# A change to a kernel

A Trainium2 kernel in Tile. Each change is traced through the code before it is run; then its result is given, and at the end why.

## The inputs

From the reference program:

~~~python
kernel_name = 'mk_gnn_ffn_d1_gnn_r16_7a6314'
~~~

The reference program's inputs, by name, type and shape:

~~~text
x: float32 [3125, 256]
src: int32 [103125]
dst: int32 [103125]
L0_gnn_W1: float32 [256, 256]
L0_gnn_b1: float32 [256]
L0_gnn_W2: float32 [256, 256]
L0_gnn_b2: float32 [256]
L0_gnn_prelu_a: float32 []
L0_ffn_gate_w: float32 [256, 8]
L0_ffn_gate_b: float32 [8]
L0_ffn_W1: float32 [8, 256, 512]
L0_ffn_b1: float32 [8, 512]
L0_ffn_W2: float32 [8, 512, 256]
L0_ffn_b2: float32 [8, 256]
~~~

## The kernel

This version passes the check below. Parts that the changes do not touch are left out, as marked.

~~~python
from contextlib import ExitStack
import concourse.bass as bass
import concourse.tile as tile
from concourse import mybir
from concourse.masks import make_identity
from concourse._compat import with_exitstack
F32 = mybir.dt.float32
FR = mybir.dt.float32r
BF = mybir.dt.bfloat16
I32 = mybir.dt.int32
AF = mybir.ActivationFunctionType
ALU = mybir.AluOpType
AX = mybir.AxisListType
PSUM = bass.MemoryType.PSUM
DRAM = bass.MemoryType.DRAM
P = 128
EPS = 1e-5
N = 3125
D = 256
NT = 25
NR = N - 24 * P
NE = 103125
WIN = 6446
CR = 101
# ... lines 25 to 32 stand in the diff
    ctx: ExitStack,
    tc: tile.TileContext,
    x: bass.AP,
    src: bass.AP,
    dst: bass.AP,
    gnn_W1: bass.AP,
    gnn_b1: bass.AP,
    gnn_W2: bass.AP,
    gnn_b2: bass.AP,
    prelu_a: bass.AP,
    gate_w: bass.AP,
    gate_b: bass.AP,
    ffn_W1: bass.AP,
    ffn_b1: bass.AP,
    ffn_W2: bass.AP,
    ffn_b2: bass.AP,
    out: bass.AP,
):
    nc = tc.nc
    N, D = x.shape
    NE = src.shape[0]
    E, _, H = ffn_W1.shape
    KD = D // P
    KH = H // P
    NT = -(-N // P)
    NP = NT * P
    NF = N // P
    REM = N - NF * P
    G = 8
    NG = -(-NE // (P * G))
    C = NG * G
    S = G * P
    EF = NE // C
    ER = NE - EF * C
    BIG = float(2 * S)
    PAD_KEY = NP * NP
    assert (NP + 1) * NP < 1 << 24 and 2 * S + 1 < NP and 0 < ER and EF == P - 1
    const = ctx.enter_context(tc.tile_pool(name="const", bufs=1))
    keep = ctx.enter_context(tc.tile_pool(name="keep", bufs=1))
    dram = ctx.enter_context(tc.tile_pool(name="dram", bufs=1, space=bass.MemoryType.DRAM))
    A = dram.tile([(NP + 1) * NP, 1], F32, name="A")
    A_rows = A.rearrange("(r c) o -> r (c o)", c=NP)
    def rows_of(t):
        return min(P, N - t * P)
    def bcast(ap, n):
        return bass.AP(tensor=ap.tensor, offset=ap.offset, ap=[[0, P], [1, n]])
    ident = const.tile([P, P], F32, name="ident")
    make_identity(nc, ident)
    eps = const.tile([P, 1], F32, name="eps")
    nc.vector.memset(eps, EPS)
    lnx = keep.tile([P, NT, D], F32, name="lnx")
    xw = keep.tile([P, NT, D + 1], F32, name="xw")
    acc = keep.tile([P, NT, D + 1], F32, name="acc")
    inv_h = keep.tile([P, NT], F32, name="inv_h")
    inv_n = keep.tile([P, NT], F32, name="inv_n")
    scat = ExitStack()
    sp = scat.enter_context(tc.tile_pool(name="sp", bufs=1))
    sw = scat.enter_context(tc.tile_pool(name="sw", bufs=3))
    xp = scat.enter_context(tc.tile_pool(name="xp", bufs=3))
    ps_row = scat.enter_context(tc.tile_pool(name="ps_row", bufs=2, space=bass.MemoryType.PSUM))
    ps_a = scat.enter_context(tc.tile_pool(name="ps_a", bufs=2, space=bass.MemoryType.PSUM))
    src_i = sp.tile([P, C], I32, name="src_i")
    dst_i = sp.tile([P, C], I32, name="dst_i")
    nc.vector.memset(src_i, 0)
    nc.vector.memset(dst_i, NP)
    for t_i, e in ((src_i, src), (dst_i, dst)):
        nc.sync.dma_start(t_i[0:EF, :], e[0 : EF * C].rearrange("(p c) -> p c", c=C))
        nc.sync.dma_start(t_i[EF:P, 0:ER], e[EF * C : NE].rearrange("(o c) -> o c", o=1))
    zero = sp.tile([P, NP], F32, name="zero")
    nc.gpsimd.memset(zero, 0.0)
    for t in range(NT):
        eng = nc.sync if t % 2 else nc.scalar
        eng.dma_start(A_rows[t * P : (t + 1) * P, :], zero)
    nc.sync.dma_start(A_rows[NP : NP + 1, :], zero[0:1, :])
    wT = []
    for i, W in enumerate((gnn_W1, gnn_W2)):
        w = sp.tile([P, KD, D], F32, name=f"gw{i}")
        nc.scalar.dma_start(w, W.rearrange("(c p) i -> p c i", p=P))
        pw = ps_a.tile([P, KD, D], F32, name="pw", tag="pa")
        for c in range(KD):
# ... lines 113 to 115 left out
        nc.scalar.copy(wt, pw)
        wT.append(wt)
    gb = []
    for i, b in enumerate((gnn_b1, gnn_b2)):
        t = const.tile([P, D], F32, name=f"gb{i}")
        nc.scalar.dma_start(t, bcast(b, D))
        gb.append(t)
# ... lines 123 to 136 left out
    nc.gpsimd.iota(spare_i, pattern=[[0, NG], [1, G]], base=PAD_KEY + 1, channel_multiplier=G)
# ... lines 138 to 143 left out
    nc.gpsimd.iota(m_i, pattern=[[1, LW]], base=-(S - P), channel_multiplier=-1)
# ... lines 145 to 161 left out
    def project(t, h, wt, work, psum):
# ... lines 163 to 166 left out
        nc.scalar.copy(hT, pt)
# ... lines 168 to 170 left out
        nc.scalar.copy(xw[:, t, 0:D], px)
    def load_rows(eng, o, t):
# ... lines 173 to 175 left out
        eng.dma_start(o[0:r, :], x[t * P : t * P + r, :])
# ... lines 177 to 182 left out
    def keys_row(g):
        pr = ps_row.tile([P, G, P], F32, name="pr")
        for c in range(G):
            nc.tensor.transpose(
                pr[:, c, :], key[:, g * G + c : g * G + c + 1].to_broadcast([P, P]), ident
            )
        return pr.rearrange("p c q -> p (c q)")
    before = []
    for g in range(NG):
# ... lines 192 to 207 left out
        for c in range(G):
# ... lines 209 to 223 left out
            now.append(d)
        before = now
    scat.close()
    last_scatters = before
    ffw = ctx.enter_context(tc.tile_pool(name="ffw", bufs=1))
    W1 = ffw.tile([P, E, KD, H], F32, name="W1")
    W2 = ffw.tile([P, E, KH, D], F32, name="W2")
# ... lines 231 to 236 left out
    ) as ps_p:
        TG = 4
        groups = [list(range(a, min(a + TG, NT))) for a in range(0, NT, TG)]
        def conv(layer):
            wd = D + 1 if layer == 0 else D
            for h in range(NT):
# ... lines 243 to 251 left out
                def turned(g):
# ... lines 253 to 255 left out
                    at = atp.tile([P, TG, P], F32, name="at")
                    nc.scalar.copy(at[:, : len(g), :], pt[:, : len(g), :])
# ... lines 258 to 286 left out
        for e in range(E):
            nc.scalar.dma_start(W1[:, e], ffn_W1[e].rearrange("(k p) h -> p k h", p=P))
            nc.scalar.dma_start(W2[:, e], ffn_W2[e].rearrange("(k p) d -> p k d", p=P))
# ... lines 290 to 298 left out
    wk = ctx.enter_context(tc.tile_pool(name="wk", bufs=3))
    blk = ctx.enter_context(tc.tile_pool(name="blk", bufs=2))
    ps_s = ctx.enter_context(tc.tile_pool(name="ps_s", bufs=2, space=bass.MemoryType.PSUM))
# ... lines 302 to 304 left out
    nc.gpsimd.iota(tri_i, pattern=[[-1, E], [1, E]], base=0, channel_multiplier=0)
# ... lines 306 to 308 left out
    def prepare(ts):
# ... lines 310 to 312 left out
        for j, t in enumerate(ts):
# ... lines 314 to 323 left out
            xf = wk.tile([P, D], F32, name="xf")
            layernorm(xf, acc[:, t, :D], wk)
            pt = ps_s.tile([P, KD, P], F32, name="pt2", tag="pss")
            for k in range(KD):
                nc.tensor.transpose(pt[:, k, :], xf[:, k * P : (k + 1) * P], ident)
            nc.scalar.copy(xfT[:, :, j, :], pt)
# ... lines 330 to 335 left out
        nc.vector.tensor_reduce(red[:, :n], lg, AX.X, ALU.max)
        nc.vector.tensor_tensor(lg, lg, red[:, :n, None].to_broadcast([P, n, E]), op=ALU.subtract)
        nc.scalar.activation(lg, lg, AF.Exp)
        nc.vector.tensor_reduce(red[:, :n], lg, AX.X, ALU.add)
        nc.vector.reciprocal(red[:, :n], red[:, :n])
        nc.vector.tensor_tensor(lg, lg, red[:, :n, None].to_broadcast([P, n, E]), op=ALU.mult)
        rank = blk.tile([P, TB, E], F32, name="rank")
        for j in range(n):
            p_f = logits[:, j, None, :].to_broadcast([P, E, E])
            p_e = logits[:, j, :, None].to_broadcast([P, E, E])
# ... lines 346 to 351 left out
            nc.vector.tensor_reduce(rank[:, j, :], gt, AX.X, ALU.add)
        cw = blk.tile([P, TB, E], F32, name="cw")
        nc.vector.scalar_tensor_tensor(cw[:, :n, :], rank[:, :n, :], 2.0, lg, op0=ALU.is_lt, op1=ALU.mult)
        for j, t in enumerate(ts):
            pc = ps_s.tile([E, P], F32, name="pc", tag="pss")
            nc.tensor.transpose(pc, cw[:, j, :], ident)
            cwT = wk.tile([E, P], F32, name="cwT")
            nc.scalar.copy(cwT, pc)
# ... lines 360 to 363 left out
    def experts(ts, xfT, cw):
        n = len(ts)
        w = n * P
        for e in range(E):
# ... lines 368 to 377 left out
            for j, t in enumerate(ts):
                py = ps_y.tile([P, D], F32, name="py")
                for f in range(KH):
                    nc.tensor.matmul(
                        py, hT[:, f, j * P : (j + 1) * P], W2[:, e, f, :],
# ... lines 383 to 402 left out
def _main(ctx, tc, nc, a, out, seen):
    def pool(name, bufs, side="left", **kw):
        return tc.tile_pool(name=name, bufs=bufs, side=side, **kw)
    def apart(now, before, why):
        for o in before:
            tc.declare_no_dep(now.ins, o.ins, reason=why)
        before.append(now)
# ... lines 410 to 413 left out
    AT = dram.tile([NT * P, NT * P], BF, name="AT")
    dn = dram.tile([NT * P], F32, name="dn")
    lnd = dram.tile([N, D], F32, name="lnd")
    LROWS = 7 * NT * P + SLOTS * P
# ... lines 418 to 436 left out
    nc.vector.tensor_copy(xH[:, :, D : D + 2], one[:, None, :].to_broadcast([P, NT, 2]))
    iw = s1.enter_context(pool("iw", 1))
    identb = iw.tile([P, P], BF, name="identb")
# ... lines 440 to 456 left out
    nc.gpsimd.iota(h0r, pattern=[[2, P]], base=0, channel_multiplier=0, allow_small_or_imprecise_dtypes=True)
    h0s = first.tile([CR, P], F32, name="h0s")
    nc.gpsimd.iota(h0s, pattern=[[1, P]], base=0, channel_multiplier=0, allow_small_or_imprecise_dtypes=True)
    off = first.tile([CR, 13], F32, name="off")
    nc.gpsimd.iota(off, pattern=[[-256, 13]], base=0, channel_multiplier=0, allow_small_or_imprecise_dtypes=True)
    h0 = iw.tile([P, 13, 2], F32, name="h0")
    nc.gpsimd.iota(h0, pattern=[[256, 13], [1, 2]], base=0, channel_multiplier=2,
                   allow_small_or_imprecise_dtypes=True)
    nc.gpsimd.iota(h0[:, 12, :], pattern=[[1, 2]], base=3072, channel_multiplier=1,
# ... lines 466 to 469 left out
    R = {}
    def find(b0, b1):
# ... lines 472 to 478 left out
        nc.vector.tensor_tensor(lt, pf[:, :, 0:64], h0[:, b0:b1, 0:1].to_broadcast([P, nb, 64]), op=ALU.is_lt)
        nc.vector.tensor_reduce(cnt[:, b0:b1], lt, AX.X, ALU.add)
# ... lines 481 to 484 left out
    def fetch(b):
        k, ng, base = batch_of(b)
# ... lines 487 to 498 left out
    def norm_a(c):
        xt = first.tile([P, 5, D], F32, name="xt", bufs=2)
        xts[c] = xt
        if c < 20:
            eng = nc.scalar if c % 10 else nc.sync
            eng.dma_start(xt, a["x"][c * P : (c + 5) * P].rearrange("(t p) d -> p t d", p=P))
# ... lines 505 to 515 left out
    def norm_b(c):
# ... lines 517 to 522 left out
        for t in range(c, c + 5):
# ... lines 524 to 531 left out
            nc.scalar.copy(xH[0:r, t, 0:D], ln[0:r])
# ... lines 533 to 537 left out
    iol = iw.tile([P, P], BF, name="iol")
    nc.gpsimd.iota(iol, pattern=[[1, P]], base=0, channel_multiplier=0, allow_small_or_imprecise_dtypes=True)
    ioc = iw.tile([P, 50], BF, name="ioc")
    nc.gpsimd.iota(ioc, pattern=[[1, 50]], base=0, channel_multiplier=0, allow_small_or_imprecise_dtypes=True)
# ... lines 542 to 545 left out
    def keys(b):
        k, ng, base = batch_of(b)
        src = R[b][0:ng, 0, :]
        dst = R[b][0:ng, 1, :]
        sq = wk.tile([P, P], F32, name="sq")
        nc.scalar.activation(sq[0:ng], dst, AF.Square, scale=8.0, bias=qb[0:ng, b : b + 1])
        nb = wk.tile([P, P], I32, name="nb")
        nc.vector.tensor_scalar(nb[0:ng], src, 1.0 / 128, -63.5 / 128, op0=ALU.mult, op1=ALU.add)
        kk = wk.tile([P, 2, P], BF, name="kk")
        nc.vector.scalar_tensor_tensor(kk[0:ng, 0], nb[0:ng], -128.0, src, op0=ALU.mult, op1=ALU.add)
        nc.vector.scalar_tensor_tensor(kk[0:ng, 1], nb[0:ng], 2.0, sq[0:ng], op0=ALU.mult, op1=ALU.add)
        pk = ps_k.tile([P, 2, P], BF, name="pkk", tag="pk")
        for j in range(2):
            nc.tensor.transpose(pk[:, j, 0:ng], kk[0:ng, j, :], identb[0:ng, 0:ng])
        k2 = wk.tile([P, 2, P, 2], BF, name="k2")
        nc.scalar.copy(k2[:, :, 0:ng, :], pk[:, :, 0:ng, None].to_broadcast([P, 2, ng, 2]))
        return k2
    def build(b, k2, step):
        k, ng, base = batch_of(b)
        ab = afp.tile([P, NT, 2, P], FR, name="ab")
        if k == 1:
            nc.vector.tensor_copy(ab[:, :, 0, :], one[:, 1:2, None].to_broadcast([P, NT, P]))
        for g0 in range(0, ng, G):
            n = min(G, ng - g0)
            ohl = ohp.tile([P, G, P], BF, name="ohl")
            nc.vector.tensor_tensor(
                ohl[:, 0:n].rearrange("p g (a b) -> p g a b", b=2),
                iol.rearrange("p (a b) -> p a b", b=2)[:, None, :, :].to_broadcast([P, n, 64, 2]),
                k2[:, 0, g0 : g0 + n, None, :].to_broadcast([P, n, 64, 2]), op=ALU.is_equal,
            )
            ohc = ohp.tile([P, G, 50], BF, name="ohc")
            nc.vector.tensor_tensor(
                ohc[:, 0:n].rearrange("p g (a b) -> p g a b", b=2),
                ioc.rearrange("p (a b) -> p a b", b=2)[:, None, :, :].to_broadcast([P, n, 25, 2]),
                k2[:, 1, g0 : g0 + n, None, :].to_broadcast([P, n, 25, 2]), op=ALU.is_equal,
# ... lines 581 to 586 left out
            if k == 2:
                q0 = g0 % 64
                av = ab[:, :, g0 // 64, :].rearrange("p n (k g) -> p n k g", k=2)[:, :, :, q0 : q0 + n]
                nc.scalar.copy(av.rearrange("p n k (h g) -> p n k h g", g=8), pv)
            else:
                for h in range((n + 7) // 8):
                    m = min(8, n - 8 * h)
                    nc.scalar.copy(ab[:, :, 0, g0 + 8 * h : g0 + 8 * h + m], pv[:, :, 0, h, 0:m])
# ... lines 595 to 613 left out
    def split_ef(t, m, pe, work):
        bi = binv[0:m, t : t + 1]
        if pe.shape[1] > D:
            nc.scalar.copy(deg_e[0:m, t : t + 1], pe[0:m, D : D + 1])
# ... lines 618 to 638 left out
    for b in range(13):
        def step(i, ab):
# ... lines 641 to 653 left out
            if i == 3:
                mms.append(gather1(2 * b, ab))
            if i == 7:
                mms.append(gather1(2 * b + 1, ab))
# ... lines 658 to 663 left out
    def spread(c0, w, g):
        ab = abp.tile([P, 2560], BF, name="ab2").rearrange("p (t n) -> p t n", t=5)
        nc.sync.dma_start_transpose(ab[:, :, 0:w], AT[c0 : c0 + w, g * 640 : g * 640 + 640])
        ar = arp.tile([P, 2560], FR, name="ar2").rearrange("p (t n) -> p t n", t=5)
        for q in range(5):
            nc.scalar.copy(ar[:, q, 0:w], ab[:, q, 0:w])
# ... lines 670 to 682 left out
    for i in range(2):
# ... lines 684 to 686 left out
        nc.scalar.copy(wt[:, 0], wf)
        nc.vector.tensor_tensor(wt[:, 1], wf, wt[:, 0], op=ALU.subtract)
        wT.append(wt)
# ... lines 690 to 698 left out
    nc.vector.tensor_copy(ones, one[:, 0:1].to_broadcast([P, P]))
# ... lines 700 to 702 left out
    nc.gpsimd.iota(fill[:, :, 1], pattern=[[1, LROWS // P]], base=0, channel_multiplier=LROWS // P)
# ... lines 704 to 709 left out
    def to_nodes(c, steps):
        c0, w = CH[c]
        acc = [ps_a.tile([P, 512], F32, name=f"acc{k}") for k in range(2)]
        pd = ps_p.tile([P, 512], F32, name="pd", tag="pp")
        for g in range(5):
            ab, ar = ready.pop(g) if c == 0 and g in ready else spread(c0, w, g)
            dp = wk2.tile([P, 512], FR, name="dp")
            with nc.allow_low_precision(reason="integers up to 640"):
                nc.vector.tensor_reduce(dp[:, 0:w], ab[:, :, 0:w].rearrange("p t n -> p n t"), AX.X, ALU.add)
# ... lines 719 to 733 left out
        for k in range(2):
            gf = wk2.tile([P, 512], F32, name="gf")
            nc.vector.tensor_tensor(gf[:, 0:w], acc[k][:, 0:w], drow[:, 0:w], op=ALU.mult)
            nc.scalar.copy(gh[:, k, 0, 0:w], gf[:, 0:w])
            nc.vector.tensor_tensor(gh[:, k, 1, 0:w], gf[:, 0:w], gh[:, k, 0, 0:w], op=ALU.subtract)
        return gh
    def project(c, gh):
        c0, w = CH[c]
        hh = wk2.tile([P, 2, 2, 512], FR, name="hh", bufs=1)
        def one_half(o):
            def go():
                ph = ps_p.tile([P, 512], F32, name="ph", tag="pp")
# ... lines 746 to 756 left out
                nc.scalar.copy(hh[:, o, 0, 0:w], r1[:, 0:w])
                nc.vector.tensor_tensor(hh[:, o, 1, 0:w], r1[:, 0:w], hh[:, o, 0, 0:w], op=ALU.subtract)
            return go
        def second():
            for s0 in range(0, w, P):
                n = (c0 + s0) // P
                px = ps_p.tile([P, D], F32, name="px", tag="pp")
# ... lines 764 to 768 left out
                nc.scalar.copy(xw2[:, n, 0:D], px)
                nc.vector.tensor_tensor(xw2[:, n, D + 2 :], px, xw2[:, n, 0:D], op=ALU.subtract)
        return [one_half(0), one_half(1), lambda: None, second]
    steps = []
    for c in range(len(CH)):
        gh = to_nodes(c, steps)
        for f in steps:
            f()
        steps = project(c, gh)
    for f in steps:
        f()
    s2b.close()
    nc.sync.dma_start(dinv, dn.rearrange("(n p) -> p n", p=P))
    for b in range(13):
        k = 2 if b < 12 else 1
        c0, w = 256 * b, 128 * k
        acc = [ps_a.tile([P, 512], F32, name=f"acc{q}") for q in range(k)]
        for n0 in (0, 10, 20):
            nn = min(10, NT - n0)
            ab = abp.tile([P, 2560], BF, name="ab2").rearrange("p (n c) -> p n c", n=10)
            nc.sync.dma_start(
                ab[:, 0:nn, 0:w], AT[n0 * P : (n0 + nn) * P, c0 : c0 + w].rearrange("(n p) c -> p n c", p=P)
            )
            ar = arp.tile([P, 2560], FR, name="ar2").rearrange("p (n c) -> p n c", n=10)
            for n in range(0, nn, 5):
                nc.scalar.copy(ar[:, n : n + 5, 0:w], ab[:, n : n + 5, 0:w])
            for q in range(k):
                m = P if k == 2 else NR
                for n in range(nn):
                    for j in range(2):
                        v = slice(0, D) if j == 0 else slice(D + 2, W)
                        nc.tensor.matmul(acc[q][0:m, 0:D], ar[:, n, q * P : q * P + m], xw2[:, n0 + n, v],
                                         start=(n0 + n + j == 0), stop=(n0 + n == NT - 1 and j == 1))
        for q in range(k):
            split_ef(2 * b + q, P if k == 2 else NR, acc[q][:, 0:D], None)
    xbp.close()
    w1_pool = ctx.enter_context(pool("w1", 1, reuse_waits="tile"))
    W1 = w1_pool.tile([P, E, 2, 2, H], FR, name="W1")
    b1c8 = w1_pool.tile([P, E, H], F32, name="b1c8")
    xg_pool = ctx.enter_context(pool("xg", 1, reuse_waits="tile"))
    gp = ExitStack()
    gc = gp.enter_context(pool("gc", 1, reuse_waits="tile"))
    gw = gp.enter_context(pool("gw", 1, reuse_waits="tile"))
    gx = ExitStack()
    gn = gx.enter_context(pool("gn", 1, reuse_waits="tile"))
    sp2.close()
    abx.close()
    abp = s2.enter_context(pool("abp2", 2, "right", reuse_waits="tile"))
    sp3 = ExitStack()
    ps_q = sp3.enter_context(pool("ps_q", 2, "right", space=PSUM, reuse_waits="tile"))
    sp4 = ExitStack()
    ps_a = sp4.enter_context(pool("ps_a2", 2, space=PSUM, reuse_waits="tile"))
    identf = const.tile([P, P], F32, name="identf")
    make_identity(nc, identf)
    b2c = gc.tile([P, D], F32, name="b2c")
    nc.scalar.dma_start(b2c, bcast(a["gnn_b2"], D))
    gatew = gc.tile([P, 2, E], F32, name="gatew")
    nc.scalar.dma_start(gatew, a["gate_w"].rearrange("(k p) e -> p k e", p=P))
    gateb = gc.tile([P, E], F32, name="gateb")
    nc.scalar.dma_start(gateb, bcast(a["gate_b"], E))
    oma = gc.tile([P, 1], F32, name="oma")
    nc.vector.tensor_scalar(oma, nslope, 1.0, None, op0=ALU.add)
    tri = gc.tile([P, E, E], BF, name="tri")
    nc.gpsimd.iota(tri, pattern=[[1, E], [-1, E]], base=0, channel_multiplier=0,
                   allow_small_or_imprecise_dtypes=True)
    nc.vector.tensor_scalar(tri, tri, 0.0, None, op0=ALU.is_gt)
    trib = gc.tile([P, P], BF, name="trib")
    nc.gpsimd.iota(trib, pattern=[[1, P]], base=0, channel_multiplier=-1, allow_small_or_imprecise_dtypes=True)
    nc.vector.tensor_scalar(trib, trib, 0.0, None, op0=ALU.is_gt)
    oneb = gc.tile([P, P], BF, name="oneb")
    nc.vector.memset(oneb, 1.0)
    ebase = gc.tile([P, E], F32, name="ebase")
    nc.gpsimd.iota(ebase, pattern=[[NT * P, E]], base=0, channel_multiplier=0, allow_small_or_imprecise_dtypes=True)
    kc = gc.tile([P, 2, E], F32, name="kc")
    nc.gpsimd.iota(kc, pattern=[[1, 2], [0, E]], base=0, channel_multiplier=0,
                   allow_small_or_imprecise_dtypes=True)
    ent = gc.tile([P, NT, 2, 4], I32, name="ent")
    for i, t0, n in ((0, 24, 1), (1, 0, 24)):
        for j in range(2):
            nc.gpsimd.iota(ent[:, i : i + n, :, j], pattern=[[P, n], [0, 2]], base=t0 * P, channel_multiplier=1)
    nc.vector.memset(ent[:, :, :, 2:4], 0)
# ... lines 850 to 857 stand in the diff
    lo = gc.tile([1, E, E], F32, name="lo")
    nc.vector.tensor_scalar(lo, tri[0:1].rearrange("p e f -> p f e"), -1.0, 1.0, op0=ALU.mult, op1=ALU.add)
    sl_f = gc.tile([1, SLOTS, 1], F32, name="sl_f")
    nc.gpsimd.iota(sl_f, pattern=[[1, SLOTS], [0, 1]], base=0, channel_multiplier=0,
                   allow_small_or_imprecise_dtypes=True)
    used = gc.tile([1, 1, E], F32, name="used")
    tabs = const.tile([1, 2, SLOTS], I32, name="tabs")
    def load_w(dst, raw, es, eng):
# ... lines 866 to 874 stand in the diff
    def rows_of(ap, b):
        k, t, r = span(b)
        return ap[t * P : t * P + k * P if k == 2 else N].rearrange("(q p) d -> p q d", q=k)
    F = {}
    def before(b):
        k, t, r = span(b)
        xt = gn.tile([P, 2, D], F32, name="xt2", bufs=2)
        nc.sync.dma_start(xt[0:r, 0:k], rows_of(a["x"], b))
        lb = gn.tile([P, 2, D], F32, name="lb", bufs=2)
        nc.sync.dma_start(lb[0:r, 0:k], rows_of(lnd, b))
        nc.gpsimd.tensor_tensor(lb[0:r, 0:k], lb[0:r, 0:k], b2c[0:r, None].to_broadcast([r, k, D]), op=ALU.add)
        F[b] = [xt, lb]
    def finish1(b, accs):
        k, t, r = span(b)
        u = F[b][1][0:r, 0:k]
        for q in range(k):
            nc.vector.scalar_tensor_tensor(u[:, q], accs[q][0:r, 0:D], dinv[0:r, t + q : t + q + 1], u[:, q],
                                           op0=ALU.mult, op1=ALU.add)
        xf = gn.tile([P, 2, D], F32, name="xf")
        nc.scalar.activation(xf[0:r, 0:k], u, AF.Relu, scale=-1.0)
        F[b].append(xf)
    def finish2(b):
        k, t, r = span(b)
        xt, lb, xf = F[b]
        u, x2 = lb[0:r, 0:k], xt[0:r, 0:k]
        nc.vector.scalar_tensor_tensor(u, xf[0:r, 0:k], oma[0:r], u, op0=ALU.mult, op1=ALU.add)
        nc.vector.tensor_tensor(x2, u, x2, op=ALU.add)
        nc.sync.dma_start(rows_of(acc_d[0:N], b), x2)
        st2 = gn.tile([P, 2, 6], F32, name="st2", bufs=2)
        mv2 = gn.tile([P, 2, 2], F32, name="mv2", bufs=2)
        for q in range(k):
            nc.vector.bn_stats(st2[0:r, q], x2[:, q])
        for q in range(k):
            nc.vector.bn_aggr(mv2[0:r, q], st2[0:r, q])
        rs2 = gn.tile([P, 2], F32, name="rs2", bufs=2)
        nc.scalar.activation(rs2[0:r, 0:k], mv2[0:r, 0:k, 1], AF.Sqrt, bias=eps[0:r], scale=1.0)
        F[b] += [mv2, rs2]
    def finish3(b):
        k, t, r = span(b)
        xt, lb, xf, mv2, rs2 = F[b]
        nc.vector.reciprocal(rs2[0:r, 0:k], rs2[0:r, 0:k])
        for q in range(k):
            nc.vector.tensor_scalar(xf[0:r, q], xt[0:r, q], mv2[0:r, q, 0:1], rs2[0:r, q : q + 1],
                                    op0=ALU.subtract, op1=ALU.mult)
        nc.sync.dma_start(rows_of(lnd, b), xf[0:r, 0:k])
    def finish4(b):
        k, t, r = span(b)
        xf = F[b][2]
        pt = ps_q.tile([P, 2, 2, P], F32, name="pt", tag="pp")
        for q in range(k):
            for j in range(2):
                nc.tensor.transpose(pt[:, q, j, 0:r], xf[0:r, q, j * P : j * P + P], identf[0:r, 0:r])
        xfT = gn.tile([P, 2, 2, P], F32, name="xfT")
        nc.scalar.copy(xfT[:, 0:k, :, 0:r], pt[:, 0:k, :, 0:r])
        F[b] = xfT
    def finish5(b):
        k, t, r = span(b)
        i = (t + 1) % NT
        xfT = F.pop(b)
        pg = ps_q.tile([P, 2, E], F32, name="pg", tag="pp")
        for q in range(k):
            for j in range(2):
                nc.tensor.matmul(pg[0:r, q], xfT[:, q, j, 0:r], gatew[:, j], start=(j == 0), stop=(j == 1))
        nc.vector.tensor_tensor(lgA[0:r, i : i + k], pg[0:r, 0:k], gateb[0:r, None].to_broadcast([r, k, E]), op=ALU.add)
    listed = []
    def gate1(i, k):
        lg = lgA[:, i : i + k]
        red = gw.tile([P, 8], F32, name="red")[:, 0:k]
        nc.vector.tensor_reduce(red, lg, AX.X, ALU.max)
        nc.vector.tensor_tensor(lg, lg, red[:, :, None].to_broadcast([P, k, E]), op=ALU.subtract)
        nc.scalar.activation(lg, lg, AF.Exp)
    def gate2(i, k):
        lg = lgA[:, i : i + k]
        red = gw.tile([P, 8], F32, name="red")[:, 0:k]
        nc.vector.tensor_reduce(red, lg, AX.X, ALU.add)
        nc.vector.reciprocal(red, red)
        nc.vector.tensor_tensor(lg, lg, red[:, :, None].to_broadcast([P, k, E]), op=ALU.mult)
    def gate3(i, k):
        lg = lgA[:, i : i + k]
        pf = lg[:, :, None, :].to_broadcast([P, k, E, E])
        pe = lg[:, :, :, None].to_broadcast([P, k, E, E])
        eq = gw.tile([P, 8, E, E], BF, name="eq")[:, 0:k]
        nc.vector.tensor_tensor(eq, pf, pe, op=ALU.is_equal)
        gt = gw.tile([P, 8, E, E], BF, name="gt")[:, 0:k]
        nc.vector.tensor_tensor(gt, pf, pe, op=ALU.is_gt)
        nc.vector.tensor_tensor(eq, eq, tri[:, None].to_broadcast([P, k, E, E]), op=ALU.mult)
        nc.vector.tensor_tensor(gt, gt, eq, op=ALU.add)
        rank = gw.tile([P, 8, E], F32, name="rank")[:, 0:k]
        nc.vector.tensor_reduce(rank, gt, AX.X, ALU.add)
# ... lines 964 to 975 stand in the diff
        nc.vector.tensor_tensor(mk, rank[:, :, None, :].to_broadcast([P, k, 2, E]),
                                kc[:, None].to_broadcast([P, k, 2, E]), op=ALU.is_equal)
        pos = gw.tile([P, 8, E], F32, name="pos")[:, 0:k]
        nc.vector.tensor_tensor(pos, pp, ebase[:, None].to_broadcast([P, k, E]), op=ALU.add)
        wm = gw.tile([P, 8, 2, E], F32, name="wm")[:, 0:k]
        nc.vector.tensor_tensor(wm, mk, lg[:, :, None, :].to_broadcast([P, k, 2, E]), op=ALU.mult)
        nc.vector.tensor_tensor(mk, mk, pos[:, :, None, :].to_broadcast([P, k, 2, E]), op=ALU.mult)
        nc.vector.tensor_reduce(ent.bitcast(F32)[:, i : i + k, :, 2], wm, AX.X, ALU.add)
        dst = gw.tile([P, 8, 2], F32, name="dst")[:, 0:k]
        nc.vector.tensor_reduce(dst, mk, AX.X, ALU.add)
        dsti = gw.tile([P, 8, 2], I32, name="dsti", bufs=2)[:, 0:k]
        nc.vector.tensor_scalar(dsti, dst, float(LROWS - 1), None, op0=ALU.min)
        for q in range(k):
            r = NR if i + q == 0 else P
            for j in range(2):
                d = nc.gpsimd.indirect_dma_start(
                    out=lst, out_offset=bass.IndirectOffsetOnAxis(ap=dsti[0:r, q, j : j + 1], axis=0),
                    in_=ent[0:r, i + q, j, :], in_offset=None,
                )
                apart(d, listed, "distinct rows of the list")
    def count(name, pc):
        f = gw.tile([1, 1, E], F32, name=name)
        fi = gw.tile([1, E], I32, name=name + "i")
        nc.vector.tensor_scalar(fi, pc, 1.0 / P, (-63.5 if name == "full" else 63.5) / P, op0=ALU.mult, op1=ALU.add)
        nc.vector.tensor_copy(f[:, 0], fi)
        return f
    def places(f, s0, s1, step, first_row):
        le = gw.tile([1, E, E], F32, name="le")
        nc.vector.tensor_tensor(le, lo, f.to_broadcast([1, E, E]), op=ALU.mult)
        cend = gw.tile([1, 1, E], F32, name="cend")
        nc.vector.tensor_reduce(cend[:, 0, :], le, AX.X, ALU.add)
        S7, n = E - 1, s1 - s0
        past = gw.tile([1, SLOTS, S7], BF, name="past")[:, 0:n]
        nc.vector.tensor_tensor(past, sl_f[:, 0:n].to_broadcast([1, n, S7]), cend[:, :, 0:S7].to_broadcast([1, n, S7]),
                                op=ALU.is_ge)
        se = gw.tile([1, 2, SLOTS], F32, name="se")[:, :, 0:n]
        nc.vector.tensor_reduce(se[:, 0], past, AX.X, ALU.add)
        nc.vector.tensor_tensor(past, past, step[:, :, 0:S7].to_broadcast([1, n, S7]), op=ALU.mult)
        nc.vector.tensor_reduce(se[:, 1], past, AX.X, ALU.add)
# ... lines 1015 to 1023 stand in the diff
        cend = places(full, 0, EARLY, step, 0.0)
        nc.vector.tensor_tensor(used, full, cend, op=ALU.subtract)
        nc.vector.tensor_scalar(used, used, float(EARLY), 0.0, op0=ALU.add, op1=ALU.max)
# ... lines 1027 to 1034 stand in the diff
        nc.vector.tensor_scalar(step, f, -1.0, float(NT), op0=ALU.mult, op1=ALU.add)
        nc.vector.tensor_tensor(step, step, used, op=ALU.subtract)
        nc.vector.tensor_tensor(step[:, :, 0 : E - 1], step[:, :, 0 : E - 1], used[:, :, 1:], op=ALU.add)
        places(f, EARLY, SLOTS, step, used[:, 0, 0:1])
    def fetch_rows(s):
# ... lines 1040 to 1046 stand in the diff
        rows[s] = (le_, xg)
    rows, xTs, hbs, hTs, evs = {}, {}, {}, {}, {}
    parts = [(b, t0) for b in [12] + list(range(12)) for t0 in (0, 10, 20)]
    abs_, ars = {}, {}
    def load(c):
        b, t0 = parts[c]
        tt = min(10, NT - t0)
        w = P * span(b)[0]
        ab = abp.tile([P, 2560], BF, name="ab2")[:, 0 : 10 * w].rearrange("p (n c) -> p n c", n=10)
        nc.sync.dma_start_transpose(ab[:, 0:tt, :], AT[256 * b : 256 * b + w, t0 * P : (t0 + tt) * P])
        abs_[c] = ab
    def convert(c):
        b, t0 = parts[c]
        tt = min(10, NT - t0)
        w = P * span(b)[0]
        ab = abs_.pop(c)
        ar = arp.tile([P, 2560], FR, name="ar2").rearrange("p (n c) -> p n c", n=10)
        h = (tt + 1) // 2
        nc.scalar.copy(ar[:, 0:h, 0:w], ab[:, 0:h, :])
        nc.vector.tensor_copy(ar[:, h:tt, 0:w], ab[:, h:tt, :])
        ars[c] = ar
    def products(c, acc):
        b, t0 = parts[c]
        ar = ars.pop(c)
        for q in range(span(b)[0]):
            for n in range(min(10, NT - t0)):
                t = t0 + n
                m = P if t < 24 else NR
                for j in range(2):
                    nc.tensor.matmul(acc[q][:, 0:D], ar[0:m, n, q * P : q * P + P], efH[0:m, t, j],
                                     start=(t + j == 0), stop=(t == NT - 1 and j == 1))
    ET = mybir.EngineType
    sched = ExitStack()
    sched.enter_context(tc.manual_schedule(engines={ET.PE, ET.DVE, ET.SP, ET.Activation}))
    for c in range(2):
        load(c)
    convert(0)
    load(2)
    convert(1)
    accs = {}
    order = [12] + list(range(12))
    for c, (b, t0) in enumerate(parts):
        u, j = divmod(c, 3)
        p1 = order[u - 1] if u >= 1 else None
        p2 = order[u - 2] if u >= 2 else None
        if j == 0:
            accs[b] = [ps_a.tile([P, 512], F32, name=f"acc{q}") for q in range(span(b)[0])]
            before(b)
        if c + 3 < len(parts):
            load(c + 3)
        if c + 2 < len(parts):
            convert(c + 2)
        products(c, accs[b])
        if j == 0:
            if p2 is not None:
                finish4(p2)
            if p1 is not None:
                finish1(p1, accs.pop(p1))
            if u < 8:
                load_w(W1, a["ffn_W1"], slice(u, u + 1), nc.scalar)
            if u == 8:
                nc.scalar.dma_start(b1c8, bcast(a["ffn_b1"], E * H).rearrange("p (e h) -> p e h", e=E))
        if j == 1:
            if p1 is not None:
                finish2(p1)
            if p2 is not None:
                finish5(p2)
        if j == 2:
            if p1 is not None:
# ... lines 1116 to 1135 stand in the diff
    efp.close()
    fp = ExitStack()
    fc = fp.enter_context(pool("fc", 1, "right", reuse_waits="tile"))
    fw = fp.enter_context(pool("fw", 2, "right", reuse_waits="tile"))
    ps_h = fp.enter_context(pool("ps_h", 2, space=PSUM, reuse_waits="tile"))
    ps_t = fp.enter_context(pool("ps_t", 2, space=PSUM, reuse_waits="tile"))
    W2 = fc.tile([P, E, 2, 4, D], FR, name="W2")
    for e in range(E):
        load_w(W2, a["ffn_W2"], slice(e, e + 1), nc.sync)
    b2c8 = fc.tile([P, E, D], F32, name="b2c8")
    nc.sync.dma_start(b2c8, bcast(a["ffn_b2"], E * D).rearrange("p (e h) -> p e h", e=E))
    def turn_x(s):
        xg = rows[s][1]
        pt = ps_t.tile([P, 4, P], F32, name="pt4")
        for j in range(2):
            nc.tensor.transpose(pt[:, j], xg[:, j * P : j * P + P], identf)
        xT = fw.tile([P, 2, 2, P], FR, name="xT")
        nc.scalar.copy(xT[:, 0], pt[:, 0:2])
        nc.vector.tensor_tensor(xT[:, 1], pt[:, 0:2], xT[:, 0], op=ALU.subtract)
        xTs[s] = xT
    def hidden(s, hb):
        ep = nc.tensor.value_load(tabs[0:1, 0, s : s + 1], min_val=0, max_val=E - 1)
        ev = nc.vector.value_load(tabs[0:1, 0, s : s + 1], min_val=0, max_val=E - 1)
        xT = xTs.pop(s)
        ph = ps_h.tile([P, H], F32, name="ph")
        i = 0
        for k in range(2):
            for wj, xj in ((0, 0), (0, 1), (1, 0)):
                nc.tensor.matmul(ph, xT[:, xj, k], W1[:, bass.ds(ep, 1), wj, k].rearrange("p a b -> p (a b)"),
                                 start=(i == 0), stop=(i == 5))
                i += 1
        nc.vector.tensor_tensor(hb, ph, b1c8[:, bass.ds(ev, 1)].rearrange("p a b -> p (a b)"), op=ALU.add)
        hbs[s] = hb
        evs[s] = ep, ev
    def gelu(s):
        nc.scalar.activation(hbs[s], hbs[s], AF.Gelu)
    def turn_h(s):
        hb = hbs.pop(s)
        pt = ps_t.tile([P, 4, P], F32, name="pt4")
        for j in range(4):
            nc.tensor.transpose(pt[:, j], hb[:, j * P : j * P + P], identf)
        hT = fl.tile([P, 2, 4, P], FR, name="hT")
        nc.scalar.copy(hT[:, 0], pt)
        nc.vector.tensor_tensor(hT[:, 1], pt, hT[:, 0], op=ALU.subtract)
        hTs[s] = hT
    def result(s):
        le_, hT = rows.pop(s)[0], hTs.pop(s)
        ep, ev = evs.pop(s)
        py = ps_y.tile([P, D], F32, name="py")
        i = 0
        for k in range(4):
            for wj, xj in ((0, 0), (0, 1), (1, 0)):
                nc.tensor.matmul(py, hT[:, xj, k], W2[:, bass.ds(ep, 1), wj, k].rearrange("p a b -> p (a b)"),
                                 start=(i == 0), stop=(i == 11))
                i += 1
        yo = fl.tile([P, D], F32, name="yo")
        nc.vector.tensor_tensor(yo, py, b2c8[:, bass.ds(ev, 1)].rearrange("p a b -> p (a b)"), op=ALU.add)
        nc.scalar.activation(yo, yo, AF.Copy, scale=le_.bitcast(F32)[:, 2:3])
        nc.gpsimd.indirect_dma_start(
            out=acc_d, out_offset=bass.IndirectOffsetOnAxis(ap=le_[:, 1:2], axis=0), in_=yo, in_offset=None,
            compute_op=ALU.add,
        )
    def early(s):
# ... lines 1199 to 1248 stand in the diff
            turn_h(i)
        if h < SLOTS:
            gelu(h)
        if 0 < i:
            result(i - 1)
        if i == 0:
            gate2(17, 8)
        if i == 1:
            rank = gate3(17, 8)
        if i == 3:
            gate4(17, 8, rank)
        if i == 4:
            places_late()
            dsum = const.tile([P, 1], F32, name="dsum")
            nc.vector.tensor_reduce(dsum, deg_e, AX.X, ALU.add)
            pn = ps_q.tile([1, 1], F32, name="pn", tag="pp")
            nc.tensor.matmul(pn, dsum, one[:, 0:1], start=True, stop=True)
            nc.vector.tensor_copy(seen, pn)
    sched.close()
    fp.close()
    gp.close()
    sp3.close()
    half = 12 * P
    for j, eng in ((0, nc.sync), (1, nc.scalar)):
        rows_ = slice(j * half, (j + 1) * half)
        eng.dma_start(out[rows_].rearrange("(s r) d -> s (r d)", s=16), acc_d[rows_].rearrange("(s r) d -> s (r d)", s=16))
    nc.sync.dma_start(out[24 * P : N], acc_d[24 * P : N])
def layout(I):
    import numpy as np
    src = np.concatenate([np.asarray(I["src"], np.int32), np.zeros(16 * WIN + 112 - NE, np.int32)])
    dst = np.concatenate([np.asarray(I["dst"], np.int32), np.full(16 * WIN + 112 - NE, 4095, np.int32)])
    sw = np.lib.stride_tricks.sliding_window_view
    win = np.concatenate([sw(src, 128)[::16], sw(dst, 128)[::16]], 1)
    fine = np.concatenate([dst[15 : 16 * WIN : 16], np.full(CR * 64 - WIN, 4095, np.int32)]).reshape(CR, 64)
    prev = np.concatenate([np.zeros((1, 64), np.int32), fine[:-1]])
    last = np.concatenate([np.full(1, -1, np.int32), fine[:-1, 63]])[:, None]
    nz = (np.arange(CR) > 0).astype(np.int32)[:, None]
    tab = np.concatenate([fine, prev, last, nz], 1)
    T = lambda w: np.ascontiguousarray(np.asarray(w).T)
    w = {}
    for k, n in (("ffn_W1", H), ("ffn_W2", D)):
        w[k] = np.ascontiguousarray(np.asarray(I["L0_" + k]).reshape(E, -1, P, n).transpose(2, 0, 1, 3))
    return {"wT0": T(I["L0_gnn_W1"]), "wT1": T(I["L0_gnn_W2"]), "win": np.ascontiguousarray(win),
            "tab": np.ascontiguousarray(tab), **w}
_RAW = [
    "x", "src", "dst", "L0_gnn_W1", "L0_gnn_b1", "L0_gnn_W2", "L0_gnn_b2", "L0_gnn_prelu_a",
    "L0_ffn_gate_w", "L0_ffn_gate_b", "L0_ffn_W1", "L0_ffn_b1", "L0_ffn_W2", "L0_ffn_b2",
]
def program(tc, raw, lay, out):
    lay = dict(lay, x=raw["x"])
    for k in ("gnn_b1", "gnn_b2", "ffn_b1", "ffn_b2"):
        lay[k] = raw["L0_" + k]
    lay.update(prelu_a=raw["L0_gnn_prelu_a"], gate_w=raw["L0_ffn_gate_w"], gate_b=raw["L0_ffn_gate_b"])
    with tc.tile_pool(name="seen", bufs=1) as sp:
        seen = sp.tile([1, 1], I32, name="seen")
        main(tc, lay, out, seen)
        n = tc.nc.values_load(seen[0:1, 0:1], min_val=0, max_val=NE)
    with tc.If(n != NE):
        general(tc, *[raw[k] for k in _RAW], out)
def kernel(**inputs):
    import numpy as _np
    import concourse.bacc as _bacc
    import concourse.tile as _tile
    from concourse import mybir as _mybir
    from concourse.bass_utils import run_bass_kernel_spmd as _run
    nc = _bacc.Bacc("TRN2", target_bir_lowering=False, num_devices=1)
    arrays = {}
    def take(name, a):
        a = _np.ascontiguousarray(a)
        if a.ndim == 0:
            a = a.reshape(1)
        arrays[f"in_{name}_dram"] = a
        return nc.dram_tensor(f"in_{name}_dram", a.shape, _mybir.dt.from_np(a.dtype), kind="ExternalInput").ap()
    raw = {k: take(k, inputs[k]) for k in _RAW}
    lay = {k: take("lay_" + k, a) for k, a in layout(inputs).items()}
    o = nc.dram_tensor(
        "out_0_dram", inputs["x"].shape, _mybir.dt.from_np(_np.dtype("float32")), kind="ExternalOutput"
    ).ap()
    with _tile.TileContext(nc) as tc:
        program(tc, raw, lay, o)
    r = _run(nc, [arrays], core_ids=[0])
    return r.results[0]["out_0_dram"]
~~~

## The check

Each version is built for the chip and then run in the instruction-level simulator with its race detector on. The run must end, and the outputs must be finite and agree with the reference within bounds. A version can fail by a data race, a semaphore race, a deadlock, NaN or inf, wrong values, a read of memory that it has not written, or a refusal by the build. The simulator fills memory that was never written with NaN and refuses most reads of bytes that still belong to an earlier tile. Tile gives a tile its slot at its first write; tiles of one tag take their slots in the order in which the code first writes them, while other ready work may be reordered; a deadlock over slots is found when the kernel is built.

## Change 1, to the kernel above

~~~diff
--- before.py
+++ after.py
@@ -25,8 +25,9 @@
 G = 16
 E = 8
 H = 512
-EARLY = 12
+EARLY = 16
 HB = 8
+XB = 6
 SLOTS = 56
 @with_exitstack
 def general(
@@ -850,8 +851,8 @@
     lgA = gc.tile([P, NT, E], F32, name="lgA")
     nc.vector.memset(lgA[:, 0], 0.0)
     mbA = gc.tile([P, NT, E], BF, name="mbA")
-    pmA = gc.tile([P, NT, E], BF, name="pmA")
-    nc.vector.memset(pmA[:, 0], 0.0)
+    base = [gc.tile([P, 1, E], BF, name="base0")]
+    nc.vector.memset(base[0], 0.0)
     valid = gc.tile([P, 1], F32, name="valid")
     nc.gpsimd.iota(valid, pattern=[[0, 1]], base=0, channel_multiplier=1, allow_small_or_imprecise_dtypes=True)
     nc.vector.tensor_scalar(valid, valid, float(NR), None, op0=ALU.is_lt)
@@ -866,9 +867,12 @@
         eng.dma_start(
             dst.bitcast(F32)[:, es, 1], raw[:, es]
         )
-    def split_w(dst, e, eng):
+    def split_h(dst, e):
+        nc.scalar.copy(dst[:, e, 0], dst.bitcast(F32)[:, e, 1])
+    def split_w(dst, e, eng, late=False):
         raw = dst.bitcast(F32)[:, e, 1]
-        nc.scalar.copy(dst[:, e, 0], raw)
+        if eng is not nc.vector or not late:
+            nc.scalar.copy(dst[:, e, 0], raw)
         eng.tensor_tensor(dst[:, e, 1], raw, dst[:, e, 0], op=ALU.subtract)
     def span(b):
         return (2, 2 * b, P) if b < 12 else (1, 24, NR)
@@ -964,12 +968,16 @@
         nc.vector.tensor_scalar(mbA[:, i : i + k], rank, 2.0, None, op0=ALU.is_lt)
         if i == 0:
             nc.vector.tensor_scalar(mbA[:, 0], mbA[:, 0], valid, None, op0=ALU.mult)
-        for q in range(i, min(i + k, NT - 1)):
-            nc.vector.tensor_tensor(pmA[:, q + 1], pmA[:, q], mbA[:, q], op=ALU.add)
+        new = gw.tile([P, 1, E], F32, name="new")
+        nc.vector.tensor_reduce(new[:, 0], mbA[:, i : i + k].rearrange("p q e -> p e q"), AX.X, ALU.add)
+        base.append(gc.tile([P, 1, E], BF, name=f"base{len(base)}"))
+        nc.vector.tensor_tensor(base[-1], base[-2], new, op=ALU.add)
         return rank
     def gate4(i, k, rank):
         pp = ps_q.tile([P, 8, E], F32, name="pp", tag="pp")[:, 0:k]
-        nc.tensor.matmul(pp, oneb, pmA[:, i : i + k], start=True, stop=False)
+        nc.tensor.matmul(pp, oneb, base[-2].to_broadcast([P, k, E]), start=True, stop=False)
+        for q in range(1, k):
+            nc.tensor.matmul(pp[:, q:], oneb, mbA[:, i : i + k - q], start=False, stop=False)
         nc.tensor.matmul(pp, trib, mbA[:, i : i + k], start=False, stop=True)
         lg = lgA[:, i : i + k]
         mk = gw.tile([P, 8, 2, E], F32, name="mk")[:, 0:k]
@@ -1015,9 +1023,9 @@
         nc.vector.scalar_tensor_tensor(se[:, 1], se[:, 1], first_row, sl_f[:, 0:n, 0], op0=ALU.add, op1=ALU.add)
         nc.vector.tensor_copy(tabs[:, :, s0:s1], se)
         return cend
-    def places_early(i):
+    def places_early():
         pc = ps_q.tile([1, E], F32, name="pc", tag="pp")
-        nc.tensor.matmul(pc, oneb[:, 0:1], pmA[:, i], start=True, stop=True)
+        nc.tensor.matmul(pc, oneb[:, 0:1], base[-1][:, 0], start=True, stop=True)
         full = count("full", pc)
         step = gw.tile([1, 1, E], F32, name="step")
         nc.vector.tensor_scalar(step, full, -1.0, float(NT), op0=ALU.mult, op1=ALU.add)
@@ -1027,8 +1035,7 @@
         nc.vector.tensor_tensor(used, used, full, op=ALU.min)
     def places_late():
         pc = ps_q.tile([1, E], F32, name="pc", tag="pp")
-        nc.tensor.matmul(pc, oneb[:, 0:1], pmA[:, NT - 1], start=True, stop=False)
-        nc.tensor.matmul(pc, oneb[:, 0:1], mbA[:, NT - 1], start=False, stop=True)
+        nc.tensor.matmul(pc, oneb[:, 0:1], base[-1][:, 0], start=True, stop=True)
         f = count("rest", pc)
         nc.vector.tensor_tensor(f, f, used, op=ALU.subtract)
         step = gw.tile([1, 1, E], F32, name="step")
@@ -1040,7 +1047,7 @@
         row = nc.sync.value_load(tabs[0:1, 1, s : s + 1], min_val=0, max_val=LROWS // P - 1)
         le_ = xg_pool.tile([P, 4], I32, name="le_", bufs=EARLY + 8)
         nc.sync.dma_start(le_, lst.rearrange("(j p) c -> j p c", p=P)[bass.ds(row, 1)].rearrange("j p c -> p (j c)"))
-        xg = xg_pool.tile([P, D], F32, name="xg", bufs=8)
+        xg = xg_pool.tile([P, D], F32, name="xg", bufs=XB)
         nc.gpsimd.indirect_dma_start(
             out=xg, out_offset=None, in_=lnd, in_offset=bass.IndirectOffsetOnAxis(ap=le_[:, 0:1], axis=0)
         )
@@ -1116,20 +1123,19 @@
                 finish3(p1)
             if 1 <= u < 9:
                 split_w(W1, u - 1, nc.gpsimd)
-        for i, k, v in ((0, 5, 4), (5, 6, 7), (11, 6, 10)):
+        for i, k, v in ((0, 7, 5), (7, 6, 8), (13, 4, 10)):
             if (u, j) == (v, 2):
                 gate1(i, k)
             if (u, j) == (v + 1, 0):
                 gate2(i, k)
-            if (u, j) == (v + 1, 1):
+            if (u, j) == (v + 1, 2):
                 rank = gate3(i, k)
+                if i == 7:
+                    places_early()
             if (u, j) == (v + 2, 0):
                 gate4(i, k, rank)
-        if (u, j) == (9, 1):
-            places_early(11)
-        for s in {(10, 2): (0, 1, 2), (11, 0): (3, 4, 5), (11, 1): (6, 7)}.get((u, j), ()):
+        for s in {(11, 1): (0, 1, 2), (11, 2): (3, 4, 5)}.get((u, j), ()):
             fetch_rows(s)
-    finish4(10)
     finish1(11, accs.pop(11))
     sp4.close()
     s2.close()
@@ -1199,50 +1205,58 @@
         hidden(s, fw.tile([P, H], F32, name="hb", bufs=HB))
         if s + 2 < HB + 1:
             turn_x(s + 2)
-        if 1 <= s < 5:
-            fetch_rows(s + 7)
+        if s + XB < EARLY:
+            fetch_rows(s + XB)
     turn_x(0)
     turn_x(1)
     early(0)
+    finish4(10)
     early(1)
     finish2(11)
+    early(2)
     finish5(10)
-    early(2)
     finish3(11)
+    split_h(W2, 0)
     early(3)
-    split_w(W2, 0, nc.vector)
     finish4(11)
+    split_w(W2, 0, nc.vector, True)
+    split_h(W2, 1)
     early(4)
-    split_w(W2, 1, nc.vector)
-    split_w(W2, 2, nc.gpsimd)
     finish5(11)
     gate1(17, 8)
+    split_w(W2, 1, nc.vector, True)
+    split_w(W2, 2, nc.gpsimd)
     early(5)
-    split_w(W2, 3, nc.vector)
     for s in range(5):
         gelu(s)
+    split_h(W2, 3)
     early(6)
     gelu(5)
-    split_w(W2, 4, nc.vector)
+    split_w(W2, 3, nc.vector, True)
+    split_h(W2, 4)
     split_w(W2, 5, nc.gpsimd)
     gelu(6)
     early(7)
     gelu(7)
-    split_w(W2, 6, nc.vector)
-    split_w(W2, 7, nc.vector)
+    split_w(W2, 4, nc.vector, True)
+    split_h(W2, 6)
+    split_w(W2, 7, nc.gpsimd)
+    split_w(W2, 6, nc.vector, True)
     gx.close()
     fl = fp.enter_context(pool("fl", 2, reuse_waits="tile"))
     ps_y = fp.enter_context(pool("ps_y", 2, space=PSUM, reuse_waits="tile"))
     sched.close()
     sched.enter_context(tc.manual_schedule(engines={ET.PE, ET.DVE, ET.SP}))
     for i in range(0, SLOTS + 1):
+        if HB + XB <= i + HB + XB < EARLY:
+            fetch_rows(i + HB + XB)
         if EARLY <= i + 5 < SLOTS:
             fetch_rows(i + 5)
-        if i < 3:
-            turn_x(i + 9)
+        if HB + 1 <= i + HB + 1 < EARLY:
+            turn_x(i + HB + 1)
         if EARLY <= i + 2 < SLOTS:
             turn_x(i + 2)
-        h = i + 8 if i < 4 else i + 1 if i + 1 >= EARLY else SLOTS
+        h = i + HB if i + HB < EARLY else i + 1 if i + 1 >= EARLY else SLOTS
         if h < SLOTS:
             hidden(h, fw.tile([P, H], F32, name="hb", bufs=HB))
         if i < SLOTS:
~~~

### Trace

1. Hunks in order.
 - EARLY goes 12→16, and XB=6 is new.
 - pmA is replaced by the list base of [P,1,E] bf16 tiles in gc.
 - split_h is new, and split_w gains `late`.
 - gate3 reduces mbA into gw tile new and appends a base tile.
 - gate4 adds shifted matmuls into pp (ps_q, tag pp).
 - places_early and places_late read base[-1].
 - xg bufs goes 8→6, and le_ becomes 24.
 - Gate groups become (0,7), (7,6), (13,4), with early fetches at (11,1) and (11,2).
 - finish4(10) leaves its place ahead of finish1(11).
 - early(s) and the final loop get new fetch and turn indices, and the finish and split calls are reordered.

2. Are the gate inputs ready? finish5 runs at (u,1) for order[u-2]. At u=2 it gives index 0, at u=5 indices 5 and 6, at u=8 indices 11 and 12, at u=10 indices 15 and 16. gate1 runs at (5,2), (8,2) and (10,2), so each group is complete. The last gate4 falls at (12,0), which exists because there are 39 parts. Groups 7+6+4+8 make 25. Closed.

3. Does base hold the right prefix? base0 is memset before use. gate3(0) appends base1 (7 tiles), gate3(7) base2 (13), gate3(13) base3 (17), gate3(17) base4 (25). Each gate4 runs before the next gate3, so base[-2] is the prefix before its own group. The names base1 to base4 differ and gc lives until gp.close(). Per-partition counts are at most 25, exact in bf16. `new` is F32.

4. Shifted matmuls: for k=7, q=1 writes pp[:,1:] (6 entries) from mbA[:, i:i+6], and q=6 writes one entry from one. Position p receives mbA[i..i+p-1], then trib adds the within-tile part. The start=True matmul covers all k*E columns, so later start=False ones accumulate, as the Trainium skill's PSUM page says for set bits. One bank, one engine. Closed.

5. Are 16 early slots guaranteed? The 13 tiles hold 2*(53+12*128)=3178 entries. At least (3178-8*127)/128 = 16.9 blocks are full, hence 17 ≥ 16. gate4(7) at (10,0) writes those rows before the fetch at (11,1). Closed.

6. xg with six slots: fetches 0..5 fill them. early(0) does turn_x(2), then fetch 6 into slot 0, already turned. early(7) fetches 13 into the slot of 7, turned in early(5). At i=0, fetch 14 takes the slot of 8, turned in early(6). At i=1, fetch 15 takes the slot of 9, turned at i=0. At i=11, fetch 16 takes the slot of 10, turned at i=1. xT has two slots: at i=6 turn_x(15) follows hidden(13), and at i=14 turn_x(16) follows hidden(14). At most about 16 le_ tiles are live, against 24. Closed.

7. hb: at i=0 hidden(8) takes the slot of hb0, whose last reader turn_h(0) is later in the text. Is this a cycle? On PE, hidden(8)'s matmuls need ph and xT but no hb slot, so PE proceeds to turn_h(0)'s transposes, and the DVE add into hb8 then runs. The same holds through i=7 with hidden(15). No cycle.

8. W2 splits: split_h writes part 0 before each late vector split for 0, 1, 3, 4 and 6. Expert 1 gets split_h then split_w(...,True). Experts 2, 5 and 7 use gpsimd, where the condition `eng is not nc.vector or not late` does the copy. All eight are covered, with SBUF operands only.

9. The moved finish4(10): who holds its buffers? `xf = gn.tile([P, 2, D], F32, name="xf")` names no bufs, and gn is `pool("gn", 1, ...)`, so xf has one slot. At (12,2) p1 is order[11]=10, so finish3(10) writes normalized rows into xf of b=10. Its PE readers are the transposes in finish4(10). finish1(11) makes a new xf and writes it with `nc.scalar.activation(xf[0:r, 0:k], u, AF.Relu, scale=-1.0)`. Inside the loop finish4(p2) always precedes finish1(p1), which frees the slot first.

10. Does PE reach finish4(10) without that Relu? The text now runs: finish1(11), turn_x(0), turn_x(1), early(0), finish4(10). The active schedule is manual for PE, DVE, SP and Activation, and is closed only after gx.close(), so these engines keep code order here.
 - ACT: the Relu of finish1(11) waits for xf's slot, hence for finish4(10)'s transposes. Behind it stands `nc.scalar.copy(xT[:, 0], pt[:, 0:2])` of turn_x(0).
 - PE: turn_x(0) and turn_x(1) transposes, then hidden(0)'s matmuls, which read xT[:, xj, k] for xj=0 and so need that ACT copy. Then turn_x(2), and only then finish4(10)'s transposes.
 The chain is Relu → finish4(10) transposes → hidden(0) matmuls → ACT copy of turn_x(0) → Relu. It closes on itself.

11. Can anything break it? A second xf slot would, but neither the tile nor the pool gives one, and `reuse_waits="tile"` adds no slot. Reordering on ACT would, but Activation is in the manual set. The old text had finish4(10) ahead of finish1(11), so PE reached the transposes before hidden(0). Compare step 7: there the late reader on PE stood behind nothing that needed the waiting engine, whereas here hidden(0) does.

12. Other moved finishes: finish2(11), finish3(11), then finish4(11) keep their own order. finish5(10) pops xfT of 10 before finish4(11) writes the next xfT. Nothing further there.

13. Weighing: gates, prefix sums, the early count, and the xg, hb and W2 handling all close. The single xf slot forms a cycle between ACT and PE that holds for any data. Slots are assigned while the kernel is built, so the expected first failure is a deadlock found there, before any value or race could be judged.

Verdict before the run: it deadlocks (chance of passing: 4 in 100).

### Result

The version deadlocked.

~~~text
DeadlockException: Deadlock detected!
Tile xf_9726 (needed by I-9727, InstActivation from kernel.py::898) is waiting for a slot of tag 'xf' (without tag= or offset=, a tile's tag is its name) of pool 'gn' (bufs=1); all of that tag's slots are held by xf_9599.
If the tiles on a line above must be live at the same time, raise bufs= for their tag or give some of them another tag.
  line 1341, in kernel: with _tile.TileContext(nc) as tc:
~~~

## Trying a fix

Steps 9 to 11 found this fault. Tile xf_9726, needed by activation I-9727, is the Relu output of finish1(11); xf_9599, holding the only slot of tag xf in gn, is batch 10's tile. finish4(10) alone must return ahead of finish1(11).

~~~diff
--- before.py
+++ after.py
@@ -1137,4 +1137,5 @@
         for s in {(11, 1): (0, 1, 2), (11, 2): (3, 4, 5)}.get((u, j), ()):
             fetch_rows(s)
+    finish4(10)
     finish1(11, accs.pop(11))
     sp4.close()
@@ -1211,5 +1212,4 @@
     turn_x(1)
     early(0)
-    finish4(10)
     early(1)
     finish2(11)
~~~

The transposes of batch 10 now stand on PE before hidden(0), and need only finish3(10), so the slot of xf is free for the Relu of finish1(11). The order of tiles in tag pp stays the same, finish5(9) has already read the one xfT, and no memory is added. The remaining risk is a second fault behind the deadlock, in the gates, the space or the later fetches; steps 2 to 8 and 12 recount cleanly. Chance of passing: 87 in 100.

The patched version passed the check.

The run confirms that one moved call ends the cycle and that no second fault lay behind it; the patched version was not run on a chip. The patch cures the fault but gives up the change's later place for `finish4(10)`. "must return" overstates it: step 11 names a second `xf` slot as another cure. "need only finish3(10)" is false: the transposes also need `identf` and a slot of tag `pp`.

## Why change 1 failed

The rule is that a single-slot tile's last reader must not stand, in a fixed engine order, behind work that needs, directly or through other engines, an instruction queued on the writer's engine after the first write of the tag's next tile. It comes from the code, which gives one slot and a manual order, and from the message, which shows the slot never freed. The starting kernel was protected because `finish4(10)` stood ahead of `finish1(11)`.

On a chip. The build stops while the instructions are being ordered, so no program exists and nothing reaches a chip.

The trace in hindsight. The forecast was right, and by the real cause. Step 10 decided it, resting on the single slot found in step 9 and on the manual set that step 10 itself names and step 11 repeats. Step 2 calls the `gate4` at (12,0) the last; it is only the last in the loop over `parts`, and `gate4(17, 8, rank)` follows at `i == 3`. Step 11 says that the late reader of step 7 stood behind nothing that needed the waiting engine, which is too wide: the matmuls of `hidden(8)` read `xT[:, 1]`, which `nc.vector` writes. That write is queued ahead of the blocked add, so it closes no cycle. The recount agrees: 2*(53+12*128) is 3178, (3178-1016)/128 is about 16.9, at most 16 `le_` tiles are live against 24, and the gate groups sum to 25.

The patched version keeps the base list, the shifted matmuls, `XB`, the `hb` reuse and the W2 order unchanged, so its pass supports steps 2 to 8 in the simulator. Of step 12, it supports the order of the finishes for block 11 and the place of `finish5(10)`. Step 11's remark on a second `xf` slot was not put to a run by it.

To carry over. When a reader of a single-slot tile is moved past the next write of its tag under a manual schedule, list what now stands ahead of that reader on its engine, and check whether any of it needs an instruction queued behind the blocked write.
